# A change to a kernel

A Trainium2 kernel in raw Bass. Each change is traced through the code before it is run; then its result is given, and at the end why.

## The inputs

From the reference program:

~~~python
kernel_name = 'mk_sandwich_d1_jaxref_r4_e4b3e1'
~~~

The reference program's inputs, by name, type and shape:

~~~text
L0_attn_x: float32 [8, 512, 256]
L0_attn_W_qkv: float32 [768, 256]
L0_attn_W_o: float32 [256, 256]
L0_attn_W_LTM: float32 [16, 16, 16]
L0_attn_V_gs: float32 [16]
L0_attn_V_T0: float32 [16]
L0_attn_beta_tau: float32 [16]
L0_attn_beta_gm: float32 [16]
L0_attn_C_ch: float32 [16]
L0_attn_gamma: float32 [16]
L0_attn_alpha_ppd: float32 [1]
L0_attn_IC_threshold: float32 [1]
L0_ffn_W_fc: float32 [1024, 256]
L0_ffn_W_proj: float32 [256, 1024]
~~~

## The kernel

This version passes the check below. Parts that the changes do not touch are left out, as marked.

~~~python
from contextlib import ExitStack
import numpy as np
import concourse.bass as bass
from concourse import mybir
F32 = mybir.dt.float32
F32R = mybir.dt.float32r
BF16 = mybir.dt.bfloat16
ALU = mybir.AluOpType
ACT = mybir.ActivationFunctionType
AX = mybir.AxisListType
B, L, D, H, DK, F = 8, 512, 256, 16, 16, 1024
P = 128
KT = D // P
HALVES = KT
HH = H // HALVES
TILES = L // P
FT = F // P
GRP = 4
SLOTS = 16
HS = SLOTS // HALVES
NS = 4
NZ = 4
NV = 8
NU = 3
LN_EPS = 1e-5
STEPS, BETA, THRESHOLD = 5, 0.9, 1.0
def spike_count(y):
    mem, spikes = np.float32(0), 0
    for _ in range(STEPS):
        reset = np.float32(mem - np.float32(THRESHOLD) > 0)
        mem = np.float32(np.float32(BETA) * mem + y) - reset * np.float32(THRESHOLD)
        spikes += int(mem - np.float32(THRESHOLD) > 0)
    return spikes
def spike_drives():
    out = []
    for k in range(1, STEPS + 1):
        low, high = np.float32(0), np.float32(2)
        while np.nextafter(low, high, dtype=np.float32) < high:
            mid = np.float32((low + high) / 2)
            low, high = (mid, high) if spike_count(mid) < k else (low, mid)
        out.append(float(low))
    return out
DRIVES = spike_drives()
BELOW_ONE = float(np.nextafter(np.float32(1), np.float32(0)))
def step_features(s):
    j = s % HS
    first = j // 2 + 8 * (j % 2)
    return s // HS, (first, first + 4)
def build(nc, x, w_qkv, w_o, w_fc, w_proj, w_ltm, head_params, shared_params, ident, head_mask, pick, out):
    ctx = ExitStack()
    with ctx:
        def sb(name, shape, dt=F32):
            return ctx.enter_context(nc.sbuf_tensor(name, shape, dt))
        def ps(name, shape):
            return ctx.enter_context(nc.psum_tensor(name, shape, F32))
        def sem(name):
            return ctx.enter_context(nc.semaphore(name))
        wqkv_s = sb("wqkv_s", [P, 2, KT, 3 * D], F32R)
        wfc_s = sb("wfc_s", [P, 2, KT, F], F32R)
        wo_sb = sb("wo_sb", [P, HALVES, D])
        wproj_sb = sb("wproj_sb", [P, FT, D])
        ident_sb = sb("ident_sb", [P, P])
# ... lines 63 to 78 left out
        eps_sb = sb("eps_sb", [P, 2])
        ksum = sb("ksum", [P, KT, H])
        stats = [sb(f"stats{i}", [P, TILES, 6]) for i in range(4)]
        moments = [sb(f"moments{i}", [P, TILES, 2]) for i in range(4)]
        dev = [sb(f"dev{i}", [P, TILES]) for i in range(4)]
        rdev = [sb(f"rdev{i}", [P, TILES]) for i in range(4)]
# ... lines 85 to 97 left out
        v_rows = nc.dram_tensor("v_rows", (2 * HALVES, P, L), F32, kind="Internal").ap()
        state = sb("state", [P, NS, 2, L])
        prod = sb("prod", [P, NZ, 2, L])
        yt = sb("yt", [P, HALVES, L])
        oo = sb("oo", [P, TILES, D])
        x1 = [sb(f"x1_{i}", [P, TILES, D]) for i in range(2)]
        x1f = sb("x1f", [P, KT, L])
        x1t = sb("x1t", [P, 2, KT, L], F32R)
        hr = sb("hr", [P, 2, L])
        ht = sb("ht", [P, FT, L])
        yf = sb("yf", [P, TILES, D])
        spk = sb("spk", [P, TILES, D])
        sign = sb("sign", [P, 2, STEPS, 2, D], BF16)
        drive_sb = sb("drive_sb", [P, STEPS])
        ident_b = sb("ident_b", [P, P], BF16)
# ... lines 113 to 115 left out
        p_u = [ps(f"p_u{i}", [P, L]) for i in range(NU)]
        p_k = ps("p_k", [P, L])
        p_y = ps("p_y", [P, L])
        p_a = ps("p_a", [P, L])
        p_c = [ps(f"p_c{i}", [P, L]) for i in range(2)]
        S = {name: sem(name) for name in """
            x_in wv_in wkq_in params_in tables_in weights_in again_in out_done
            setup_ready setup_exp centred wv_high wv_low wk_high wk_low wq_high wq_low wide_high wide_low
            ones_ready wv_mean wv_centred wkq_mean wkq_centred wide_mean wide_centred wo_centred tables_done setup_step
            n1_stats n1_var n1_dev n1_step n1_done  xt_turned xt_done xt_high xt_low
            k_proj k_sq k_var k_dev k_rdev k_spread k_scale k_done k_bank  v_proj v_done  q_proj q_done
            v_out hebb_done state_done prod_done sum_done y_done
            o_proj o_done n2_stats n2_var n2_dev n2_step n2_done x1_done
            n3_stats n3_var n3_dev n3_step n3_done  x1_turned x1t_done x1t_high x1t_low
            up_done relu_done h_done down_done yf_done
            sign_done count_done spk_done n4_stats n4_var n4_dev n4_step n4_done res_done""".split()}
        v_in = [sem(f"v_in{i}") for i in range(NV)]
        def at(value):
            return max(value, 0) if isinstance(value, int) else value
        def run(iteration):
            iteration(0, True, False, False, True)
            iteration(1, True, True, False, True)
            iteration(2, True, True, True, True)
            for g in range(3, B - 1):
                iteration(g, True, True, True, True)
            iteration(B - 1, True, True, True, False)
            iteration(B, False, True, True, False)
            iteration(B + 1, False, False, True, False)
        def tokens(u):
            return slice(u * P, (u + 1) * P)
        def heads_inside(a):
            return a.rearrange("(h e) n -> e h n", e=DK)
        def heads_first(w):
            return w.rearrange("p (c h e) -> p c h e", h=HH, e=DK)
        def heads_last(w):
            return w.rearrange("p (c e h) -> p c h e", h=HH, e=DK)
        def by_tile(a, b):
            return a[b * L:(b + 1) * L, :].rearrange("(u p) d -> p u d", p=P)
        PASSES = ((0, 0), (0, 1), (1, 0))
        block = ctx.enter_context(nc.Block())
        @block.sync
        def _(sp):
            w_rows = w_qkv.rearrange("(t p) n -> p t n", p=P)
            sp.dma_start(xa[:, :, :], by_tile(x, 0)).then_inc(S["x_in"], 16)
            sp.dma_start(ident_sb[:, :], ident).then_inc(S["tables_in"], 16)
            sp.dma_start(wqkv_raw[:, :, 2 * D:3 * D], w_rows[:, :, 2 * D:3 * D]).then_inc(S["wv_in"], 16)
            sp.dma_start(wqkv_raw[:, :, 0:2 * D], w_rows[:, :, 0:2 * D]).then_inc(S["wkq_in"], 16)
            sp.dma_start(wfc_raw, w_fc.rearrange("(t p) n -> p t n", p=P)).then_inc(S["weights_in"], 16)
            sp.dma_start(wo_sb[:, :, :], w_o.rearrange("(t p) n -> p t n", p=P)).then_inc(S["weights_in"], 16)
            sp.dma_start(wproj_sb[:, :, :], w_proj.rearrange("(t p) n -> p t n", p=P)).then_inc(S["weights_in"], 16)
            def load_x(b):
                sp.wait_ge(S["xt_turned"], at(KT * b))
                sp.dma_start(xa[:, :, :], by_tile(x, b)).then_inc(S["x_in"], 16)
            def store_v(b, half):
                sp.wait_ge(S["v_done"], at(2 * b + half + 1))
                sp.dma_start(v_rows[(2 * b + half) % 4], vf[:, half, :]).then_inc(S["v_out"], 16)
            def spread_v(b, s):
                half, features = step_features(s)
                if s % HS == 0:
                    sp.wait_ge(S["v_out"], 16 * (2 * b + half + 1))
                for i, d in enumerate(features):
                    n = 2 * (SLOTS * b + s) + i
                    sp.wait_ge(S["hebb_done"], at(n - NV + 1))
                    rows = v_rows[(2 * b + half) % 4, d * HH:(d + 1) * HH, :]
                    sp.dma_start(vrep[:, n % NV, :], rows.unsqueeze(0).broadcast_to([DK, HH, L])).then_inc(
                        v_in[n % NV], 16)
            def store_out(b):
                sp.wait_ge(S["res_done"], at(b + 1))
                sp.dma_start(by_tile(out, b), x1[b % 2][:, :, :]).then_inc(S["out_done"], 16)
            def load_again(b):
                sp.wait_ge(S["out_done"], at(16 * (b - 1)))
                sp.dma_start(x1[b % 2][:, :, :], by_tile(x, b)).then_inc(S["again_in"], 16)
            load_x(1)
            store_v(0, 0)
            for g in range(B):
                for s in range(SLOTS):
                    spread_v(g, s)
                    if s == 4: store_v(g, 1)
                    if s == 2 and g >= 3: store_out(g - 3)
                    if s == 5 and g >= 1: load_again(g - 1)
                    if s == 13 and g < B - 1: store_v(g + 1, 0)
                    if s == 12 and g < B - 2: load_x(g + 2)
            store_out(B - 3)
            load_again(B - 1)
            store_out(B - 2)
            store_out(B - 1)
            sp.wait_ge(S["out_done"], at(16 * B))
        @block.tensor
        def _(pe):
            def turn_x(b, t):
                pe.wait_ge(S["k_done"], at(2 * b))
                pe.wait_ge(S["xt_done"], at(KT * b + t))
                pe.wait_ge(S["n1_done"], at(TILES * (b + 1)))
                for u in range(TILES):
                    last = pe.transpose(p_a[:, tokens(u)], xa[:, u, t * P:(t + 1) * P], ident_sb[:, :])
                last.then_inc(S["xt_turned"], 1)
            def project(b, first_col, done, bank=p_a):
                for t in range(KT):
                    for i, j in PASSES:
                        last = pe.matmul(bank[:, :], wqkv_s[:, i, t, first_col:first_col + P], xt[:, j, t, :],
                                         start=(t == i == j == 0), stop=(t == KT - 1 and i == 1))
                last.then_inc(S[done], 1)
            def project_v(b, half):
                pe.wait_ge(S["xt_low"], at(KT * (b + 1)))
                pe.wait_ge(S["k_done"], at(2 * b + half))
                project(b, 2 * D + half * P, "v_proj")
            def project_k(b, half):
                pe.wait_ge(S["v_done"], at(2 * b + half + 1))
                project(b, D + half * P, "k_proj")
            def project_q(b, half):
                pe.wait_ge(S["k_dev"], at(2 * b + half + 1))
                project(b, half * P, "q_proj")
            def key_variance(b, half):
                pe.wait_ge(S["k_sq"], at(2 * b + half + 1))
                for u in range(TILES):
                    last = pe.matmul(p_a[:, u * HH:(u + 1) * HH], ksq[:, u * P:(u + 1) * P], mean_sb[:, :],
                                     start=True, stop=True)
                last.then_inc(S["k_var"], 1)
            def key_scale(b, half):
                pe.wait_ge(S["k_spread"], at(2 * b + half + 1))
                pe.wait_ge(S["q_done"], at(2 * b + half + 1))
                for u in range(TILES):
                    scale = krx[:, u, :, :].rearrange("p e h -> p (e h)")
                    last = pe.transpose(p_a[:, tokens(u)], scale, ident_sb[:, :])
                last.then_inc(S["k_scale"], 1)
            def sums(b, m):
                half, dl = m // 4, m % 4
                if dl == 0:
                    pe.wait_ge(S["y_done"], at(2 * b + half))
                    pe.wait_ge(S["q_done"], at(2 * b + half + 1))
                    pe.matmul(p_y[:, :], wblk[:, half, :, :].rearrange("p d h -> p (d h)"), qf[:, half, :],
                              start=True, stop=False, skip_group_check=True)
                pe.wait_ge(S["prod_done"], at(SLOTS * b + 2 * m + 2))
                for grp in range(GRP):
                    s = 2 * m + grp // 2
                    last = pe.matmul(p_y[32 * grp:32 * grp + 32, :], summer[:, half, dl, grp, :],
                                     prod[:, s % NZ, grp % 2, :], start=False, stop=(dl == 3),
                                     skip_group_check=True)
                last.then_inc(S["sum_done"], 1)
            def project_out(b, t):
                pe.wait_ge(S["relu_done"], at(FT * b - 1 + t))
                pe.wait_ge(S["y_done"], at(2 * (b + 1)))
                for i in range(2):
                    for half in range(HALVES):
                        last = pe.matmul(p_c[(t + 1) % 2][:, i * D:(i + 1) * D], yt[:, half, tokens(2 * t + i)],
                                         wo_sb[:, half, :], start=(half == 0), stop=(half == HALVES - 1))
                last.then_inc(S["o_proj"], 1)
            def down(b, u, next_too):
                if u == 0: pe.wait_ge(S["h_done"], at(FT * (b + 1)))
                if u < 2 and next_too: pe.wait_ge(S["o_done"], at(2 * (b + 1) + u + 1))
                if u >= 2: pe.wait_ge(S["yf_done"], at(TILES * b + u - 1))
                for f in range(FT):
                    last = pe.matmul(p_c[(u + 1) % 2][:, 0:D], ht[:, f, tokens(u)], wproj_sb[:, f, :],
                                     start=(f == 0), stop=(f == FT - 1))
                last.then_inc(S["down_done"], 1)
            def count_spikes(b, pair):
                pe.wait_ge(S["sign_done"], at(2 * b + pair + 1))
                pe.wait_ge(S["yf_done"], at(TILES * b + 3 + pair))
                for j in range(STEPS):
                    last = pe.matmul(p_c[(pair + 1) % 2][:, :], ident_b[:, :], sign[:, pair, j, :, :],
                                     start=(j == 0), stop=(j == STEPS - 1))
                last.then_inc(S["count_done"], 1)
            def turn_x1(b, t):
                pe.wait_ge(S["n3_done"], at(TILES * (b + 1)))
                pe.wait_ge(S["o_done"], at(2 * (b + 1)))
                pe.wait_ge(S["spk_done"], at(2 * (b - 1) + t + 1))
                for u in range(TILES):
                    last = pe.transpose(p_c[(t + 1) % 2][:, tokens(u)], oo[:, u, t * P:(t + 1) * P], ident_sb[:, :])
                last.then_inc(S["x1_turned"], 1)
            def up(b, f):
                pe.wait_ge(S["x1t_low"], at(KT * (b + 1)))
                pe.wait_ge(S["relu_done"], at(FT * b + f - 1))
                for t in range(KT):
                    for i, j in PASSES:
                        last = pe.matmul(p_c[(f + 1) % 2][:, :], wfc_s[:, i, t, f * P:(f + 1) * P], x1t[:, j, t, :],
                                         start=(t == i == j == 0), stop=(t == KT - 1 and i == 1))
                last.then_inc(S["up_done"], 1)
            def column_means(bank, src, done):
                for t in range(KT):
                    last = pe.matmul(bank, ones_sb[:, :], src[:, t, :], start=(t == 0), stop=(t == KT - 1))
                last.then_inc(S[done], 1)
# ... lines 297 to 315 left out
            def iteration(g, now, before, two_before, after):
                b, b1, b2 = g + 1, g - 1, g - 2
                for s in range(SLOTS):
                    if g == 0 and s == 1:
                        pe.wait_ge(S["weights_in"], 48)
                        pe.wait_ge(S["v_done"], 1)
                        column_means(p_c[0][:, :], wfc_raw[:, :, 0:L], "wide_mean")
                        column_means(p_c[1][:, :], wfc_raw[:, :, L:F], "wide_mean")
                    if g == 1 and s == 1:
                        pe.wait_ge(S["wo_centred"], 1)
                        pe.wait_ge(S["wide_centred"], 2)
                    if g == 1 and s == 9: pe.wait_ge(S["wide_low"], 4)
                    if before and s in (0, 1): sums(b1, 6 + s)
                    if now and s >= 4 and s % 2 == 0: sums(g, (s - 4) // 2)
                    if now:
                        if s == 0: project_v(g, 1)
                        if s == 1: project_k(g, 1)
                        if s == 2: key_variance(g, 1)
                    if before and s == 2:
                        project_out(b1, 0)
                        project_out(b1, 1)
                    if now and s == 3: project_q(g, 1)
                    if now and s == 5: key_scale(g, 1)
                    if two_before and 3 <= s < 7: down(b2, s - 3, before)
                    if after:
                        if s in (6, 7): turn_x(b, s - 6)
                        if s == 10: project_v(b, 0)
                        if s == 11: project_k(b, 0)
                        if s == 12: key_variance(b, 0)
                        if s == 13: project_q(b, 0)
                        if s == 14: key_scale(b, 0)
                    if two_before and s in (8, 9): count_spikes(b2, s - 8)
                    if before and s == 9:
                        turn_x1(b1, 0)
                        turn_x1(b1, 1)
                    if before:
                        if s == 10: up(b1, 0)
                        if s in (11, 13):
                            up(b1, s - 10)
                            up(b1, s - 9)
                        if s == 14: up(b1, 5)
                        if s == 15:
                            up(b1, 6)
                            up(b1, 7)
            run(iteration)
        @block.scalar
        def _(act):
            act.dma_start(wt[:, :], heads_inside(w_ltm)).then_inc(S["params_in"], 16)
            act.dma_start(hp[:, :, :].rearrange("p n t -> p (n t)"),
                          heads_inside(head_params.rearrange("p n t -> p (n t)"))).then_inc(S["params_in"], 16)
            act.dma_start(shp[:, :], shared_params).then_inc(S["params_in"], 16)
            act.dma_start(mask_sb[:, :], heads_inside(head_mask)).then_inc(S["tables_in"], 16)
            act.wait_ge(S["setup_ready"], 1)
            nc.scalar.activation(zt[:, :], absv[:, :], ACT.Exp, scale=-1.0).then_inc(S["setup_exp"], 1)
            def deviation(n, b):
                act.wait_ge(S[f"n{n}_var"], at(b + 1))
                eps = eps_sb[:, 1:2] if n == 4 else eps_sb[:, 0:1]
                nc.scalar.activation(dev[n - 1][:, :], moments[n - 1][:, :, 1], ACT.Sqrt, bias=eps).then_inc(S[f"n{n}_dev"], 1)
            def norm(n, b, src, dst, used, count):
                act.wait_ge(S[f"n{n}_step"], at(b + 1))
                act.wait_ge(S[used], at(count))
                for u in range(TILES):
                    nc.scalar.activation(dst[:, u, :], src[:, u, :], ACT.Identity,
                                         scale=rdev[n - 1][:, u:u + 1]).then_inc(S[f"n{n}_done"], 1)
            def norm4(b):
                act.wait_ge(S["n4_step"], at(2 * (b + 1)))
                for u in range(TILES):
                    nc.scalar.activation(spk[:, u, :], spk[:, u, :], ACT.Identity, scale=rdev[3][:, u:u + 1],
                                         bias=nmr[:, u:u + 1]).then_inc(S["n4_done"], 1)
            def copy(src, dst, ready, count, done):
                act.wait_ge(S[ready], at(count))
                nc.scalar.copy(dst, src).then_inc(S[done], 1)
            def norm1(b):
                norm(1, b, xa, xa, "x_in", 16 * (b + 1))
            def copy_xt(b, t):
                act.wait_ge(S["xt_low"], at(KT * (b - 1) + t + 1))
                copy(p_a[:, :], xf[:, t, :], "xt_turned", KT * b + t + 1, "xt_done")
                copy(xf[:, t, :], xt[:, 0, t, :], "xt_done", KT * b + t + 1, "xt_high")
            def square_k(b, half):
                act.wait_ge(S["k_proj"], at(2 * b + half + 1))
                act.wait_ge(S["k_done"], at(2 * b + half))
                nc.scalar.copy(kc[:, :], p_a[:, :])
                nc.scalar.activation(ksq[:, :], p_a[:, :], ACT.Square).then_inc(S["k_sq"], 1)
            def key_deviation(b, half):
                act.wait_ge(S["k_var"], at(2 * b + half + 1))
                nc.scalar.activation(kdev[:, :], p_a[:, 0:TILES * HH], ACT.Sqrt, bias=eps_sb[:, 0:1]).then_inc(
                    S["k_dev"], 1)
            def spread_k(b, half):
                act.wait_ge(S["k_rdev"], at(2 * b + half + 1))
                act.wait_ge(S["k_scale"], at(2 * b + half))
                scale = krd[:, :].rearrange("p (u h) -> p u h", h=HH).unsqueeze(2)
                nc.scalar.copy(krx[:, :, :, :], scale.broadcast_to([P, TILES, DK, HH])).then_inc(S["k_spread"], 1)
            def copy_v(b, half):
                act.wait_ge(S["v_out"], at(16 * (2 * (b - 1) + half + 1)))
                copy(p_a[:, :], vf[:, half, :], "v_proj", 2 * b + half + 1, "v_done")
            def copy_key(b, half):
                act.wait_ge(S["hebb_done"], DK * (2 * b + half))
                copy(kf[:, :], p_k[:, :], "k_done", 2 * b + half + 1, "k_bank")
            def copy_q(b, half):
                act.wait_ge(S["prod_done"], at(SLOTS * (b - 1) + HS * (half + 1)))
                copy(p_a[:, :], qf[:, half, :], "q_proj", 2 * b + half + 1, "q_done")
            def copy_y(b, half):
                act.wait_ge(S["o_proj"], at(2 * b))
                copy(p_y[:, :], yt[:, half, :], "sum_done", HS * b + 4 * (half + 1), "y_done")
            def copy_o(b, t):
                act.wait_ge(S["x1_turned"], at(KT * b))
                copy(p_c[(t + 1) % 2][:, :], oo[:, 2 * t:2 * t + 2, :].rearrange("p u d -> p (u d)"), "o_proj",
                     2 * b + t + 1, "o_done")
            def copy_x1t(b, t):
                act.wait_ge(S["x1t_low"], at(KT * (b - 1) + t + 1))
                copy(p_c[(t + 1) % 2][:, :], x1f[:, t, :], "x1_turned", KT * b + t + 1, "x1t_done")
                copy(x1f[:, t, :], x1t[:, 0, t, :], "x1t_done", KT * b + t + 1, "x1t_high")
            def hidden(b, f):
                act.wait_ge(S["up_done"], at(FT * b + f + 1))
                act.wait_ge(S["h_done"], at(FT * b + f - 1))
                nc.scalar.activation(hr[:, f % 2, :], p_c[(f + 1) % 2][:, :], ACT.Relu).then_inc(S["relu_done"], 1)
                act.wait_ge(S["relu_done"], at(FT * b + f + 1))
                nc.scalar.activation(ht[:, f, :], hr[:, f % 2, :], ACT.Square).then_inc(S["h_done"], 1)
            def copy_yf(b, u):
                act.wait_ge(S["sign_done"], at(2 * (b - 1) + u // 2 + 1))
                copy(p_c[(u + 1) % 2][:, 0:D], yf[:, u, :], "down_done", TILES * b + u + 1, "yf_done")
            def signs(b, pair):
                act.wait_ge(S["yf_done"], at(TILES * b + 2 * (pair + 1)))
                act.wait_ge(S["count_done"], at(2 * (b - 1) + pair + 1))
                for j in range(STEPS):
                    last = nc.scalar.activation(sign[:, pair, j, :, :], yf[:, 2 * pair:2 * pair + 2, :], ACT.Sign,
                                                bias=drive_sb[:, j:j + 1], scale=BELOW_ONE)
                last.then_inc(S["sign_done"], 1)
            def copy_count(b, pair):
                act.wait_ge(S["res_done"], at(b))
                copy(p_c[(pair + 1) % 2][:, :], spk[:, 2 * pair:2 * pair + 2, :].rearrange("p u d -> p (u d)"),
                     "count_done", 2 * b + pair + 1, "spk_done")
# ... lines 448 to 469 left out
            def iteration(g, now, before, two_before, after):
                b, b1, b2 = g + 1, g - 1, g - 2
                for s in range(SLOTS):
                    if g == 0 and s == 4:
                        act.wait_ge(S["wide_centred"], 2)
                        nc.scalar.copy(wfc_s[:, 0, :, :], wfc_raw).then_inc(S["wide_high"], 1)
                    if s == 0:
                        if now and before: copy_key(g, 0)
# ... lines 478 to 508 left out
                        if now: copy_key(g, 1)
                        if after: copy_xt(b, 1)
                        if two_before: copy_yf(b2, 3)
                        if before: norm(3, b1, x1[b1 % 2], oo, "x1_done", b1 + 1)
                        if two_before: signs(b2, 1)
                    if s == 9:
                        if two_before:
                            copy_count(b2, 0)
                            copy_count(b2, 1)
                        if before:
                            copy_x1t(b1, 0)
                            copy_x1t(b1, 1)
                    if s == 10:
                        if after: copy_v(b, 0)
                        if before: hidden(b1, 0)
                    if s == 11:
                        if now: copy_y(g, 0)
                        if two_before: deviation(4, b2)
                        if after: square_k(b, 0)
                        if before:
                            hidden(b1, 1)
                            hidden(b1, 2)
                    if s == 12:
                        if after: key_deviation(b, 0)
                        if two_before: norm4(b2)
                    if s == 13:
                        if after:
                            copy_q(b, 0)
                            spread_k(b, 0)
                        if before:
                            hidden(b1, 3)
                            hidden(b1, 4)
                    if before and s == 15: hidden(b1, 5)
            run(iteration)
        @block.vector
        def _(dve):
            v = nc.vector
            steps = [0]
            def step(ins):
                steps[0] += 1
                ins.then_inc(S["setup_step"], 1)
                dve.wait_ge(S["setup_step"], steps[0])
            def statistics(n, b, src, ready, count):
                dve.wait_ge(S[ready], at(count))
                dve.wait_ge(S[f"n{n}_var"], at(b))
                for u in range(TILES):
                    last = v.bn_stats(stats[n - 1][:, u, :], src[:, u, :])
                last.then_inc(S[f"n{n}_stats"], 1)
                dve.wait_ge(S[f"n{n}_stats"], at(b + 1))
                dve.wait_ge(S[f"n{n}_step"], at(b if n < 4 else 2 * b))
                for u in range(TILES):
                    last = v.bn_aggr(moments[n - 1][:, u, :], stats[n - 1][:, u, :])
                last.then_inc(S[f"n{n}_var"], 1)
            def scales(n, b):
                dve.wait_ge(S[f"n{n}_dev"], at(b + 1))
                dve.wait_ge(S[f"n{n}_done"], at(TILES * b))
                v.reciprocal(rdev[n - 1][:, :], dev[n - 1][:, :]).then_inc(S[f"n{n}_step"], 1)
            def spike_offsets(b):
                dve.wait_ge(S["n4_step"], at(2 * b + 1))
                for u in range(TILES):
                    last = v.tensor_scalar(nmr[:, u:u + 1], moments[3][:, u, 0:1], rdev[3][:, u:u + 1], -1.0, ALU.mult,
                                           ALU.mult)
                last.then_inc(S["n4_step"], 1)
            def centre_wide(part):
                cols = slice(part * L, (part + 1) * L)
                dve.wait_ge(S["wide_mean"], part + 1)
                v.tensor_tensor(wfc_raw[:, :, cols], wfc_raw[:, :, cols],
                                p_c[part][:, :].unsqueeze(1).broadcast_to([P, KT, L]), ALU.subtract).then_inc(
                    S["wide_centred"], 1)
            def centre_out():
                dve.wait_ge(S["weights_in"], 48)
                step(v.tensor_reduce(osum[:, :], wo_sb[:, :, :], AX.X, ALU.add))
                step(v.tensor_scalar(osum[:, :], osum[:, :], 1.0 / D, None, ALU.mult))
                for half in range(HALVES):
                    last = v.tensor_scalar(wo_sb[:, half, :], wo_sb[:, half, :], osum[:, half:half + 1], None,
                                           ALU.subtract)
                last.then_inc(S["wo_centred"], 1)
            def key_reciprocal(b, half):
                dve.wait_ge(S["k_dev"], at(2 * b + half + 1))
                dve.wait_ge(S["k_spread"], at(2 * b + half))
                v.reciprocal(krd[:, :], kdev[:, :]).then_inc(S["k_rdev"], 1)
            def norm_k(b, half):
                dve.wait_ge(S["k_scale"], at(2 * b + half + 1))
                dve.wait_ge(S["k_bank"], at(2 * b + half))
                v.tensor_tensor(kf[:, :], p_a[:, :], kc[:, :], ALU.mult).then_inc(S["k_done"], 1)
            def hebbian(b, s, i):
                n = 2 * (SLOTS * b + s) + i
                dve.wait_ge(v_in[n % NV], 16 * (n // NV + 1))
                dve.wait_ge(S["state_done"], at(n - NU + 1))
                if s % HS == 0 and i == 0:
                    dve.wait_ge(S["k_bank"], at(2 * b + s // HS + 1))
                v.tensor_tensor(p_u[n % NU][:, :], vrep[:, n % NV, :], p_k[:, :], ALU.mult).then_inc(
                    S["hebb_done"], 1)
            def scan(b, s, i):
                half, features = step_features(s)
                r = half * DK + features[i]
                n = 2 * (SLOTS * b + s) + i
                dve.wait_ge(S["hebb_done"], n + 1)
                if i == 0:
                    dve.wait_ge(S["prod_done"], at(SLOTS * b + s + 1 - NS))
                v.tensor_tensor_scan(state[:, s % NS, i, :], ret[:, r:r + 1].broadcast_to([P, L]),
                                     p_u[n % NU][:, :], 0.0, ALU.mult, ALU.add).then_inc(S["state_done"], 1)
            v.memset(eps_sb[:, 0:1], LN_EPS)
            v.memset(eps_sb[:, 1:2], LN_EPS * (2 * STEPS) ** 2)
# ... lines 613 to 667 left out
            def low_weights(first_col, high, low):
                cols = slice(first_col, first_col + D)
                dve.wait_ge(S[high], 1)
                for t in range(KT):
                    last = v.tensor_tensor(heads_last(wqkv_s[:, 1, t, cols]), heads_first(wqkv_raw[:, t, cols]),
                                           heads_last(wqkv_s[:, 0, t, cols]).bitcast(F32), ALU.subtract)
                last.then_inc(S[low], 1)
# ... lines 675 to 679 left out
            step(v.tensor_tensor(t1[:, :], t1[:, :], t2[:, :], ALU.mult))
            dve.wait_ge(S["setup_exp"], 2)
            for half in range(HALVES):
                hs = slice(half * DK, (half + 1) * DK)
# ... lines 684 to 701 left out
            norm_k(0, 0)
            def iteration(g, now, before, two_before, after):
                b, b1, b2 = g + 1, g - 1, g - 2
                for s in range(SLOTS):
                    first = s % HS == 0
                    if now and not first: hebbian(g, s, 0)
                    if s > 0 and now: scan(g, s - 1, 1)
                    if s == 0 and before: scan(b1, SLOTS - 1, 1)
                    if after and s == 0: statistics(1, b, xa, "x_in", 16 * (b + 1))
                    if before and s == 8: scales(3, b1)
                    if now:
                        if first: hebbian(g, s, 0)
                        hebbian(g, s, 1)
                        scan(g, s, 0)
                    if g == 0 and s == 1: centre_out()
                    if g == 0 and s in (2, 3): centre_wide(s - 2)
                    if after and s == 2: scales(1, b)
                    if now and s == 4: key_reciprocal(g, 1)
                    if before and s == 4: statistics(2, b1, oo, "o_done", 2 * (b1 + 1))
                    if before and s == 5: scales(2, b1)
                    if now and s == 6: norm_k(g, 1)
                    if before and s == 7: statistics(3, b1, x1[b1 % 2], "x1_done", b1 + 1)
                    if two_before and s == 10: statistics(4, b2, spk, "spk_done", 2 * (b2 + 1))
                    if two_before and s == 12:
                        scales(4, b2)
                        spike_offsets(b2)
                    if after and s == 13: key_reciprocal(b, 0)
                    if after and s == 15: norm_k(b, 0)
            run(iteration)
        @block.gpsimd
        def _(pool):
            p = nc.gpsimd
            def read(b, s):
                pool.wait_ge(S["state_done"], at(2 * (SLOTS * b + s + 1)))
                pool.wait_ge(S["sum_done"], at(HS * b + s // 2 - 1))
                if s % HS == 0:
                    pool.wait_ge(S["q_done"], at(2 * b + s // HS + 1))
                p.tensor_tensor(prod[:, s % NZ, :, :], state[:, s % NS, :, :],
                                qf[:, s // HS, :].unsqueeze(1).broadcast_to([P, 2, L]), ALU.mult).then_inc(
                    S["prod_done"], 1)
            def add_attention(b):
                pool.wait_ge(S["n2_done"], at(TILES * (b + 1)))
                pool.wait_ge(S["again_in"], at(16 * (b + 1)))
                p.tensor_tensor(x1[b % 2][:, :, :], x1[b % 2][:, :, :], oo[:, :, :], ALU.add).then_inc(S["x1_done"], 1)
            def add_feed_forward(b):
                pool.wait_ge(S["n4_done"], at(TILES * (b + 1)))
                p.tensor_tensor(x1[b % 2][:, :, :], x1[b % 2][:, :, :], spk[:, :, :], ALU.add).then_inc(S["res_done"], 1)
            def rest(value, high, low, ready, count, done):
                pool.wait_ge(S[ready], at(count))
                p.tensor_tensor(low, value, high.bitcast(F32), ALU.subtract).then_inc(S[done], 1)
            def low_x(b, t):
                rest(xf[:, t, :], xt[:, 0, t, :], xt[:, 1, t, :], "xt_high", KT * b + t + 1, "xt_low")
            def low_x1(b, t):
                rest(x1f[:, t, :], x1t[:, 0, t, :], x1t[:, 1, t, :], "x1t_high", KT * b + t + 1, "x1t_low")
            low_x(0, 0)
            low_x(0, 1)
            def low_wide(t, part):
                cols = slice(part * L, (part + 1) * L)
                rest(wfc_raw[:, t, cols], wfc_s[:, 0, t, cols], wfc_s[:, 1, t, cols], "wide_high", 1, "wide_low")
            def iteration(g, now, before, two_before, after):
                b, b1, b2 = g + 1, g - 1, g - 2
                for s in range(SLOTS):
                    if s > 0 and now: read(g, s - 1)
                    if g == 0 and 6 <= s < 10: low_wide((s - 6) // 2, s % 2)
                    if s == 0 and before: read(b1, SLOTS - 1)
                    if before and s == 6: add_attention(b1)
                    if after and s in (7, 9): low_x(b, (s - 7) // 2)
                    if before and s == 10:
                        low_x1(b1, 0)
                        low_x1(b1, 1)
                    if two_before and s == 13: add_feed_forward(b2)
            run(iteration)
def constants():
    ident = np.eye(P, dtype=np.float32)
    head_of = np.arange(P) // DK
    head_mask = (head_of[:, None] == np.arange(HH)[None, :]).astype(np.float32)
    pick = np.zeros((P, DK, P), np.float32)
    for d in range(DK):
        pick[d * HH + head_of, d, np.arange(P)] = 1.0
    return ident, head_mask, pick
def kernel(**inputs):
    import concourse.bacc as _bacc
    from concourse import mybir as _mybir
    from concourse.bass_utils import run_bass_kernel_spmd as _run
    a = {k: np.asarray(v) for k, v in inputs.items()}
    def by_value_feature(w):
        return w.reshape(HALVES, HH, DK, -1).transpose(0, 2, 1, 3).reshape(D, -1)
    w_qkv = a["L0_attn_W_qkv"]
# ... lines 790 to 804 left out
    for name, value in given.items():
        value = np.ascontiguousarray(value)
        arrays[f"in_{name}"] = value
        args.append(nc.dram_tensor(f"in_{name}", value.shape, _mybir.dt.from_np(value.dtype),
                                   kind="ExternalInput").ap())
    out = nc.dram_tensor("out", (B * L, D), _mybir.dt.float32, kind="ExternalOutput").ap()
# ... lines 811 to 814 left out
~~~

## The check

Each version is built for the chip and then run in the instruction-level simulator with its race detector on. The run must end, and the outputs must be finite and agree with the reference within bounds. A version can fail by a data race, a semaphore race, a deadlock, NaN or inf, wrong values, a read of memory that it has not written, or a refusal by the build. The simulator fills memory that was never written with NaN and refuses most reads of bytes that still belong to an earlier tile. The race detector takes semaphore waits and drains, with what follows from them, as order. Queue order serves between TensorE's matmuls and transposes, except in the row-tile case below; on another engine it does not order a compute instruction's write after an earlier compute instruction's read, whatever the distance. It also counts as data races, when nothing orders them, two engines on one PSUM bank and 32-partition quadrant, reads included; two matmuls from different row tiles of one tiling mode into one bank and quadrant; and two Pool instructions in which different Q7 cores both read or both write the same 16 partitions, the cores being counted from each operand's start partition. A wait on an engine's compute instruction covers its earlier compute instructions. Most reads of SBUF or PSUM bytes last written under another tensor's name are refused, padding included.

## Change 1, to the kernel above

~~~diff
--- before.py
+++ after.py
@@ -128,7 +128,9 @@
             o_proj o_done n2_stats n2_var n2_dev n2_step n2_done x1_done
             n3_stats n3_var n3_dev n3_step n3_done  x1_turned x1t_done x1t_high x1t_low
             up_done relu_done h_done down_done yf_done
-            sign_done count_done spk_done n4_stats n4_var n4_dev n4_step n4_done res_done""".split()}
+            sign_done count_done spk_done n4_stats n4_var n4_dev n4_step n4_done res_done
+            tail_out tail_x1 tail_var2 tail_dev2 tail_var3 tail_dev3 tail_n3 tail_turned tail_high tail_low tail_up tail_relu tail_h
+            tail_down tail_yf tail_sign_a tail_sign_v tail_count tail_var4 tail_dev4 tail_res tail_step""".split()}
         v_in = [sem(f"v_in{i}") for i in range(NV)]
         def at(value):
             return max(value, 0) if isinstance(value, int) else value
@@ -139,8 +141,6 @@
             for g in range(3, B - 1):
                 iteration(g, True, True, True, True)
             iteration(B - 1, True, True, True, False)
-            iteration(B, False, True, True, False)
-            iteration(B + 1, False, False, True, False)
         def tokens(u):
             return slice(u * P, (u + 1) * P)
         def heads_inside(a):
@@ -151,6 +151,16 @@
             return w.rearrange("p (c e h) -> p c h e", h=HH, e=DK)
         def by_tile(a, b):
             return a[b * L:(b + 1) * L, :].rearrange("(u p) d -> p u d", p=P)
+        LAST = B - 1
+        ON_ACT = 2
+        def pair_cols(pair):
+            return slice(2 * pair * P, 2 * (pair + 1) * P)
+        def part(bank, i):
+            return bank[:, i * D:(i + 1) * D]
+        turn_bank = [p_a, p_y]
+        up_bank = [p_u[2], p_k, p_u[0], p_u[1]]
+        down_bank = [p_a, p_y, p_u[2], p_k]
+        count_bank = [p_c[0], p_c[1], p_u[0], p_u[1]]
         PASSES = ((0, 0), (0, 1), (1, 0))
         block = ctx.enter_context(nc.Block())
         @block.sync
@@ -198,8 +208,11 @@
             store_out(B - 3)
             load_again(B - 1)
             store_out(B - 2)
-            store_out(B - 1)
-            sp.wait_ge(S["out_done"], at(16 * B))
+            for u in range(TILES):
+                sp.wait_ge(S["tail_res"], u + 1)
+                row = LAST * L + u * P
+                sp.dma_start(out[row:row + P, :], x1[LAST % 2][:, u, :]).then_inc(S["out_done"], 16)
+            sp.wait_ge(S["out_done"], 16 * (LAST + TILES))
         @block.tensor
         def _(pe):
             def turn_x(b, t):
@@ -348,7 +361,7 @@
                     if before and s == 9:
                         turn_x1(b1, 0)
                         turn_x1(b1, 1)
-                    if before:
+                    if before and after:
                         if s == 10: up(b1, 0)
                         if s in (11, 13):
                             up(b1, s - 10)
@@ -357,7 +370,78 @@
                         if s == 15:
                             up(b1, 6)
                             up(b1, 7)
+                    if not after:
+                        if 10 <= s < 14:
+                            up(b1, 2 * (s - 10))
+                            up(b1, 2 * (s - 10) + 1)
+                        if s == 13: down(b1, 0, False)
+                        if s == 14: down(b1, 1, False)
+                        if s == 15: down(b1, 2, False)
             run(iteration)
+            def tail_out(pair):
+                pe.wait_ge(S["y_done"], 2 * B)
+                for i in range(2):
+                    for half in range(HALVES):
+                        last = pe.matmul(part(p_u[pair], i), yt[:, half, tokens(2 * pair + i)], wo_sb[:, half, :],
+                                         start=(half == 0), stop=(half == HALVES - 1))
+                last.then_inc(S["tail_out"], 1)
+            def tail_turn(pair):
+                pe.wait_ge(S["tail_n3"], pair + 1)
+                for t in range(KT):
+                    for i in range(2):
+                        last = pe.transpose(turn_bank[pair][:, tokens(2 * t + i)],
+                                            oo[:, 2 * pair + i, t * P:(t + 1) * P], ident_sb[:, :])
+                last.then_inc(S["tail_turned"], 1)
+            def tail_up(pair, fp):
+                n = 4 * pair + fp
+                pe.wait_ge(S["tail_low"], pair + 1)
+                pe.wait_ge(S["tail_h"], at(n - 3))
+                if n in (2, 3): pe.wait_ge(S["tail_x1"], n - 1)
+                for m in range(2):
+                    f = 2 * fp + m
+                    for t in range(KT):
+                        for i, j in PASSES:
+                            last = pe.matmul(part(up_bank[n % 4], m), wfc_s[:, i, t, f * P:(f + 1) * P],
+                                             x1t[:, j, t, pair_cols(pair)], start=(t == i == j == 0),
+                                             stop=(t == KT - 1 and i == 1))
+                last.then_inc(S["tail_up"], 1)
+            def tail_down(u):
+                pe.wait_ge(S["tail_h"], 4 * (u // 2 + 1))
+                for f in range(FT):
+                    last = pe.matmul(down_bank[u][:, 0:D], ht[:, f, tokens(u)], wproj_sb[:, f, :],
+                                     start=(f == 0), stop=(f == FT - 1))
+                last.then_inc(S["tail_down"], 1)
+            def tail_count(u):
+                pe.wait_ge(S["tail_sign_a"], u + 1)
+                pe.wait_ge(S["tail_sign_v"], u + 1)
+                pe.wait_ge(S["spk_done"], 2 * LAST)
+                for j in range(STEPS):
+                    last = pe.matmul(count_bank[u][:, 0:D], ident_b[:, :], sign[:, u // 2, j, u % 2, :],
+                                     start=(j == 0), stop=(j == STEPS - 1))
+                last.then_inc(S["tail_count"], 1)
+            sums(LAST, 6)
+            down(LAST - 1, 3, False)
+            count_spikes(LAST - 1, 0)
+            sums(LAST, 7)
+            tail_out(0)
+            tail_out(1)
+            count_spikes(LAST - 1, 1)
+            tail_turn(0)
+            tail_up(0, 0)
+            tail_up(0, 1)
+            tail_turn(1)
+            tail_up(0, 2)
+            tail_up(0, 3)
+            for fp in range(4):
+                tail_up(1, fp)
+            tail_down(0)
+            tail_down(1)
+            tail_count(0)
+            tail_down(2)
+            tail_count(1)
+            tail_down(3)
+            tail_count(2)
+            tail_count(3)
         @block.scalar
         def _(act):
             act.dma_start(wt[:, :], heads_inside(w_ltm)).then_inc(S["params_in"], 16)
@@ -521,25 +605,87 @@
                     if s == 10:
                         if after: copy_v(b, 0)
                         if before: hidden(b1, 0)
+                        if not after: hidden(b1, 1)
                     if s == 11:
                         if now: copy_y(g, 0)
                         if two_before: deviation(4, b2)
                         if after: square_k(b, 0)
-                        if before:
-                            hidden(b1, 1)
-                            hidden(b1, 2)
+                        if before and after: hidden(b1, 1)
+                        if before: hidden(b1, 2)
+                        if not after: hidden(b1, 3)
                     if s == 12:
+                        if not after:
+                            hidden(b1, 4)
+                            hidden(b1, 5)
                         if after: key_deviation(b, 0)
                         if two_before: norm4(b2)
                     if s == 13:
                         if after:
                             copy_q(b, 0)
                             spread_k(b, 0)
-                        if before:
+                        if before and after:
                             hidden(b1, 3)
                             hidden(b1, 4)
-                    if before and s == 15: hidden(b1, 5)
+                        if not after:
+                            hidden(b1, 6)
+                            hidden(b1, 7)
+                    if before and after and s == 15: hidden(b1, 5)
+                    if not after:
+                        if s == 14: copy_yf(b1, 0)
+                        if s == 15:
+                            copy_yf(b1, 1)
+                            signs(b1, 0)
             run(iteration)
+            def tail_deviation(n, first, count, number):
+                act.wait_ge(S[f"tail_var{n}"], number)
+                tiles = slice(first, first + count)
+                eps = eps_sb[:, 1:2] if n == 4 else eps_sb[:, 0:1]
+                nc.scalar.activation(dev[n - 1][:, tiles], moments[n - 1][:, tiles, 1], ACT.Sqrt, bias=eps).then_inc(
+                    S[f"tail_dev{n}"], 1)
+            def tail_high(pair):
+                act.wait_ge(S["tail_turned"], pair + 1)
+                nc.scalar.copy(x1t[:, 0, :, pair_cols(pair)],
+                               turn_bank[pair][:, :].rearrange("p (t l) -> p t l", t=KT)).then_inc(S["tail_high"], 1)
+            def tail_relu(n):
+                act.wait_ge(S["tail_up"], n + 1)
+                act.wait_ge(S["tail_h"], at(n - 1))
+                act.wait_ge(S["h_done"], FT * LAST)
+                nc.scalar.activation(hr[:, n % 2, :], up_bank[n % 4][:, :], ACT.Relu).then_inc(S["tail_relu"], 1)
+            def tail_signs(u):
+                act.wait_ge(S["sign_done"], 2 * LAST)
+                copy(down_bank[u][:, 0:D], yf[:, u, :], "tail_down", u + 1, "tail_yf")
+                act.wait_ge(S["tail_yf"], u + 1)
+                act.wait_ge(S["count_done"], 2 * LAST)
+                for j in range(ON_ACT):
+                    last = nc.scalar.activation(sign[:, u // 2, j, u % 2, :], yf[:, u, :], ACT.Sign,
+                                                bias=drive_sb[:, j:j + 1], scale=BELOW_ONE)
+                last.then_inc(S["tail_sign_a"], 1)
+            copy_yf(LAST - 1, 2)
+            copy_yf(LAST - 1, 3)
+            copy_y(LAST, 1)
+            signs(LAST - 1, 1)
+            tail_deviation(2, 0, 2, 1)
+            tail_deviation(3, 0, 2, 1)
+            tail_deviation(2, 2, 2, 2)
+            tail_high(0)
+            tail_deviation(3, 2, 2, 2)
+            copy_count(LAST - 1, 0)
+            copy_count(LAST - 1, 1)
+            tail_relu(0)
+            tail_relu(1)
+            tail_high(1)
+            for n in range(2, 8):
+                tail_relu(n)
+            deviation(4, LAST - 1)
+            norm4(LAST - 1)
+            tail_signs(0)
+            tail_signs(1)
+            tail_deviation(4, 0, 1, 1)
+            tail_signs(2)
+            tail_deviation(4, 1, 1, 2)
+            tail_signs(3)
+            tail_deviation(4, 2, 1, 3)
+            tail_deviation(4, 3, 1, 4)
         @block.vector
         def _(dve):
             v = nc.vector
@@ -728,6 +874,102 @@
                     if after and s == 13: key_reciprocal(b, 0)
                     if after and s == 15: norm_k(b, 0)
             run(iteration)
+            tail_steps = [0]
+            def tail_step(ins):
+                tail_steps[0] += 1
+                ins.then_inc(S["tail_step"], 1)
+                dve.wait_ge(S["tail_step"], tail_steps[0])
+            def tail_moments(n, first, count, srcs):
+                for u, src in zip(range(first, first + count), srcs):
+                    last = v.bn_stats(stats[n - 1][:, u, :], src)
+                tail_step(last)
+                for u in range(first, first + count):
+                    last = v.bn_aggr(moments[n - 1][:, u, :], stats[n - 1][:, u, :])
+                last.then_inc(S[f"tail_var{n}"], 1)
+            def tail_reciprocal(n, first, count, number):
+                dve.wait_ge(S[f"tail_dev{n}"], number)
+                tiles = slice(first, first + count)
+                tail_step(v.reciprocal(rdev[n - 1][:, tiles], dev[n - 1][:, tiles]))
+            def tail_attention_moments(pair):
+                dve.wait_ge(S["tail_out"], pair + 1)
+                dve.wait_ge(S["n2_var"], LAST)
+                tail_moments(2, 2 * pair, 2, [part(p_u[pair], i) for i in range(2)])
+            def tail_attention(pair):
+                dve.wait_ge(S["n2_done"], TILES * LAST)
+                tail_reciprocal(2, 2 * pair, 2, pair + 1)
+                dve.wait_ge(S["again_in"], 16 * B)
+                for i in range(2):
+                    u = 2 * pair + i
+                    last = v.scalar_tensor_tensor(x1[LAST % 2][:, u, :], part(p_u[pair], i), rdev[1][:, u:u + 1],
+                                                  x1[LAST % 2][:, u, :], ALU.mult, ALU.add)
+                last.then_inc(S["tail_x1"], 1)
+                dve.wait_ge(S["tail_x1"], pair + 1)
+                dve.wait_ge(S["n3_var"], LAST)
+                tail_moments(3, 2 * pair, 2, [x1[LAST % 2][:, 2 * pair + i, :] for i in range(2)])
+            def tail_norm3(pair):
+                dve.wait_ge(S["n3_done"], TILES * LAST)
+                tail_reciprocal(3, 2 * pair, 2, pair + 1)
+                dve.wait_ge(S["x1_turned"], KT * LAST)
+                for u in (2 * pair, 2 * pair + 1):
+                    last = v.tensor_scalar(oo[:, u, :], x1[LAST % 2][:, u, :], rdev[2][:, u:u + 1], None, ALU.mult)
+                last.then_inc(S["tail_n3"], 1)
+            def tail_low(pair):
+                dve.wait_ge(S["tail_high"], pair + 1)
+                dve.wait_ge(S["up_done"], FT * LAST)
+                v.tensor_tensor(x1t[:, 1, :, pair_cols(pair)],
+                                turn_bank[pair][:, :].rearrange("p (t l) -> p t l", t=KT),
+                                x1t[:, 0, :, pair_cols(pair)].bitcast(F32), ALU.subtract).then_inc(S["tail_low"], 1)
+            def tail_hidden(pair, fp):
+                n = 4 * pair + fp
+                dve.wait_ge(S["tail_relu"], n + 1)
+                dve.wait_ge(S["down_done"], TILES * LAST)
+                v.tensor_tensor(ht[:, 2 * fp:2 * fp + 2, pair_cols(pair)],
+                                up_bank[n % 4][:, :].rearrange("p (f l) -> p f l", f=2),
+                                hr[:, n % 2, :].rearrange("p (f l) -> p f l", f=2), ALU.mult).then_inc(S["tail_h"], 1)
+            def tail_signs(u):
+                dve.wait_ge(S["tail_yf"], u + 1)
+                dve.wait_ge(S["count_done"], 2 * LAST)
+                for j in range(ON_ACT, STEPS):
+                    last = v.tensor_scalar(sign[:, u // 2, j, u % 2, :], yf[:, u, :], DRIVES[j], 2.0,
+                                           ALU.is_gt, ALU.mult)
+                last.then_inc(S["tail_sign_v"], 1)
+            def tail_spikes(u):
+                dve.wait_ge(S["tail_count"], u + 1)
+                dve.wait_ge(S["n4_done"], TILES * LAST)
+                dve.wait_ge(S["res_done"], LAST)
+                counted = count_bank[u][:, 0:D]
+                tail_moments(4, u, 1, [counted])
+                tail_reciprocal(4, u, 1, u + 1)
+                tail_step(v.tensor_scalar(spk[:, u, :], counted, moments[3][:, u, 0:1], rdev[3][:, u:u + 1], ALU.subtract,
+                                          ALU.mult))
+                v.tensor_tensor(x1[LAST % 2][:, u, :], x1[LAST % 2][:, u, :], spk[:, u, :], ALU.add).then_inc(
+                    S["tail_res"], 1)
+            scan(LAST, SLOTS - 1, 1)
+            tail_attention_moments(0)
+            tail_attention(0)
+            tail_attention_moments(1)
+            tail_norm3(0)
+            tail_attention(1)
+            tail_low(0)
+            tail_norm3(1)
+            tail_hidden(0, 0)
+            tail_hidden(0, 1)
+            tail_low(1)
+            tail_hidden(0, 2)
+            tail_hidden(0, 3)
+            statistics(4, LAST - 1, spk, "spk_done", 2 * LAST)
+            for fp in range(4):
+                tail_hidden(1, fp)
+            scales(4, LAST - 1)
+            spike_offsets(LAST - 1)
+            tail_signs(0)
+            tail_signs(1)
+            tail_spikes(0)
+            tail_signs(2)
+            tail_spikes(1)
+            tail_signs(3)
+            tail_spikes(2)
+            tail_spikes(3)
         @block.gpsimd
         def _(pool):
             p = nc.gpsimd
@@ -771,6 +1013,8 @@
                         low_x1(b1, 1)
                     if two_before and s == 13: add_feed_forward(b2)
             run(iteration)
+            read(LAST, SLOTS - 1)
+            add_feed_forward(LAST - 1)
 def constants():
     ident = np.eye(P, dtype=np.float32)
     head_of = np.arange(P) // DK
~~~

### Trace

1. Hunks in order.
 - Names: 22 `tail_*` semaphores. The visible list goes from 96 (88 plus 8 `v_in`) to 118.
 - `run`: drops the iterations for g=8 and g=9.
 - Helpers: `part`, `pair_cols`, `turn_bank`, `up_bank`, `down_bank`, `count_bank` over existing banks.
 - Sync: the last store becomes four tile stores.
 - Tensor: with `not after` (g=7), the `up` calls move earlier and `down(6,0..2)` joins the loop. Then the tail.
 - Scalar: the same shift for `hidden`, plus `copy_yf(6,0..1)` and `signs(6,0)`. Then the tail.
 - Vector: the tail for block 7, plus block 6's norm 4.
 - Pool: the last `read` and `add_feed_forward(6)`.

2. What the removed iterations owed. Tensor: sums(7,6), sums(7,7), down(6,0..3), count_spikes(6,·); all present. Scalar: copy_yf(6,0..3), copy_y(7,1), signs(6,·), copy_count(6,·), deviation(4,6), norm4(6); present. Vector: scan(7,15,1), statistics(4,6), scales, spike_offsets; present. Pool: read(7,15), add_feed_forward(6); present. hidden(6,6) and hidden(6,7) now run at s=13. Scalar lines 478 to 508 are left out, so any further work there is not judged.

3. Does g=7 deadlock? `up(6,1)` at s=10 needs `relu_done` 48, already met. `up(6,4)` and `up(6,5)` need 51 and 52, from hidden(6,2) and hidden(6,3) at Scalar s=11. `up(6,7)` needs 54, from hidden(6,5) at s=12. `sums(7,4)` at s=12 needs `y_done` 15, from copy_y(7,0) at s=11, and `prod_done` 122, from read(7,9). `down(6,0)` needs `h_done` 56 from hidden(6,7), which sits behind norm4(5). That needs `n4_step` 12 from Vector s=12, whose scan needs `prod_done` 121, i.e. read(7,8), with `sum_done` 59. None of these depends on Tensor s=13.

4. Banks of the moved downs. down(6,0) writes p_c[1] and down(6,1) writes p_c[0], last read by the relus of f=6 and f=7; `h_done` 56 covers both. down(6,2) waits `yf_done` 25 and down(6,3) waits 26, the right readers. count_spikes(6,0) waits 27 and `sign_done` 13; count_spikes(6,1) waits 28 and 14.

5. `tail_out` overwrites p_u[0] and p_u[1]. Are all scans finished? `y_done` 16 needs `sum_done` 64, hence `prod_done` 128, hence `state_done` 256. All 256 scans are done. The two column groups in one bank run one after another, so the second start clears only a finished group's bits.

6. Attention on Vector. `stats[1]` is free at `n2_var` 7, `rdev[1]` at `n2_done` 28. `tail_step` orders bn_stats before bn_aggr, and the reciprocal before its use. `scalar_tensor_tensor` takes one PSUM tensor, one [P,1] scalar and one SBUF tensor: legal. It gives oo*rdev + x1, matching norm 2 with centred `wo_sb`. x1[1] arrives under `again_in` 128. That load is issued after `out_done` 96, and load 6 was consumed before res_done 6, so the total is unambiguous.

7. Scalar/Vector interleave. Vector: var2=1, needs dev2=1, var3=1, var2=2, needs dev3=1, n3=1, needs dev2=2, var3=2, then high 1. Scalar: dev2, dev3, dev2, tail_high(0), dev3. tail_high(0) needs tail_turn(0), which needs n3=1, produced already, and count_spikes(6,1), which needs signs(6,1), earlier on Scalar. The last dev3 needs var3=2, issued before tail_low(0). No cycle.

8. Is `oo` free in tail_norm3? Transposes: `x1_turned` 14. Pool's add: statistics(3,6) waited `x1_done` 7. Scalar's norm 3: `n3_done` 28. All closed.

9. Turn layout. `tokens(2 * t + i)` starts at 256t+128i, and `"p (t l)"` has l=256, so they agree. tail_high writes x1t after PE's later transposes, and `up_done` 56 guards the low half. p_a's last reader norm_k(7,1) precedes tail_n3 on Vector; p_y's reader is covered by `y_done` 16. The passing sums group on p_y is finished by then, so a fresh start there cuts into no open group.

10. `tail_up` reuse. n=0 uses p_u[2] and n=1 uses p_k, both idle after the scans and hebbians. n=2 and n=3 wait `tail_x1` 1 and 2, after the last reads of p_u[0] and p_u[1]. n=4 waits tail_h 1, n=7 waits 4, exactly the bank's previous reader. Relu n waits tail_h n-1, releasing hr[n%2]. ACT then DVE on one bank is ordered by tail_relu.
 `ht` gets x*relu(x), which is relu squared; `"p (f l)"` matches `part(bank, m)`. `down_done` 28 frees the old `ht`.

11. Could the middle stall? PE up 4 needs tail_low 2. Vector puts low(1) after hidden(0,1); Scalar puts high(1) after relu(1); PE puts turn(1) after up 1, needing n3=2, issued before hidden(0,0). statistics(4,6) needs spk_done 14, copied before relu(0). scales(4,6) follows hidden 7, and Scalar's deviation follows relu 7.

12. Downs. p_a and p_y at tail_h 4: low(1) lies before hidden(0,2) on Vector, so both banks have been read. p_u[2] and p_k wait tail_h 8, past n=4 and n=5.

13. Signs. Scalar writes j=0,1 as ±1; Vector writes j=2..4 as 0 or 2. Each threshold still contributes a step of 2; the constant shift leaves with the mean and does not change variance. `DRIVES` holds the largest value below k spikes, so strict `is_gt` is exact. Both writers wait `count_done` 14; the count waits both sign semaphores.

14. Final order. PE: down0, down1, count0, down2, count1, down3, count2, count3. Scalar: signs0, signs1, dev 0, signs2, dev 1, signs3, dev 2, dev 3. Vector: signs0, signs1, spikes0, signs2, spikes1, signs3, spikes2, spikes3. signs1 needs only down1, already issued before count0; spikes0 needs count0 and dev 0; signs3 needs down3, after count1. It progresses. Counts 2 and 3 use p_u[0] and p_u[1] after PE has waited tail_h 8; counts 0 and 1 use p_c after `spk_done` 14.

15. tail_spikes hazards. moments[3] and rdev[3] from block 6 are freed by `n4_done` 28. spk is freed from Pool by `res_done` 7. New moments are ordered through tail_dev4, rdev and spk by tail_step. dev[3] is rewritten only after tail_var4, later than scales(4,6). No same-engine gap remains.

16. Stores: each waits `tail_res` u+1 and reads its own tile. The total is 16*(7+4)=176, all eleven stores.

17. Does the name `part` clash? centre_wide and low_wide take it as a parameter, which is local. Vector lines 613 to 667 and 684 to 701 are left out; a loop variable of that name there cannot be judged.

18. Weighing: no fault was found. The riskiest new access is tail_up's reuse of p_u[0], closed by `if n in (2, 3): pe.wait_ge(S["tail_x1"], n - 1)`. The forecast is that the version should pass.

Verdict before the run: it passes the check (chance of passing: 84 in 100).

### Result

The version passed the check. It also gave the right result on a Trainium2 chip.

## Why change 1 passed

A near version failed with a data race:

~~~text
PsumBankConflict: PSUM bank conflict (core 0): DVE READ(p_a) and the earlier Activation READ(p_a) both use PSUM bank 5, partitions 0-31, and nothing orders them: the earlier instruction is Activation instruction #599 and engine DVE is only synchronized with Activation instructions through #594.
Prior Instruction I-4209 : ACT Activation wait:S[count_done]>=14 out=[dt.bfloat16@sign_set:[[5120, 128], [1, 256]]] in=[dt.float32@p_a_set:[[512, 128], [1, 256]], dt.float32@drive_sb_set:[[5, 128], [1, 1]], 0.9999999403953552, 0] func=ActivationFunctionType.Sign 
[cut]
~~~

From that version to this one:

~~~diff
--- before.py
+++ after.py
@@ -131,5 +131,5 @@
             sign_done count_done spk_done n4_stats n4_var n4_dev n4_step n4_done res_done
             tail_out tail_x1 tail_var2 tail_dev2 tail_var3 tail_dev3 tail_n3 tail_turned tail_high tail_low tail_up tail_relu tail_h
-            tail_down tail_sign_a tail_sign_v tail_count tail_var4 tail_dev4 tail_res tail_step""".split()}
+            tail_down tail_yf tail_sign_a tail_sign_v tail_count tail_var4 tail_dev4 tail_res tail_step""".split()}
         v_in = [sem(f"v_in{i}") for i in range(NV)]
         def at(value):
@@ -653,8 +653,10 @@
                 nc.scalar.activation(hr[:, n % 2, :], up_bank[n % 4][:, :], ACT.Relu).then_inc(S["tail_relu"], 1)
             def tail_signs(u):
-                act.wait_ge(S["tail_down"], u + 1)
+                act.wait_ge(S["sign_done"], 2 * LAST)
+                copy(down_bank[u][:, 0:D], yf[:, u, :], "tail_down", u + 1, "tail_yf")
+                act.wait_ge(S["tail_yf"], u + 1)
                 act.wait_ge(S["count_done"], 2 * LAST)
                 for j in range(ON_ACT):
-                    last = nc.scalar.activation(sign[:, u // 2, j, u % 2, :], down_bank[u][:, 0:D], ACT.Sign,
+                    last = nc.scalar.activation(sign[:, u // 2, j, u % 2, :], yf[:, u, :], ACT.Sign,
                                                 bias=drive_sb[:, j:j + 1], scale=BELOW_ONE)
                 last.then_inc(S["tail_sign_a"], 1)
@@ -926,8 +928,8 @@
                                 hr[:, n % 2, :].rearrange("p (f l) -> p f l", f=2), ALU.mult).then_inc(S["tail_h"], 1)
             def tail_signs(u):
-                dve.wait_ge(S["tail_down"], u + 1)
+                dve.wait_ge(S["tail_yf"], u + 1)
                 dve.wait_ge(S["count_done"], 2 * LAST)
                 for j in range(ON_ACT, STEPS):
-                    last = v.tensor_scalar(sign[:, u // 2, j, u % 2, :], down_bank[u][:, 0:D], DRIVES[j], 2.0,
+                    last = v.tensor_scalar(sign[:, u // 2, j, u % 2, :], yf[:, u, :], DRIVES[j], 2.0,
                                            ALU.is_gt, ALU.mult)
                 last.then_inc(S["tail_sign_v"], 1)
~~~

The riskiest place is the sign stage, where two engines need the same down-projection result. In this version only Scalar reads the bank: `copy(down_bank[u][:, 0:D], yf[:, u, :], "tail_down", u + 1, "tail_yf")`. Vector waits `dve.wait_ge(S["tail_yf"], u + 1)` and then reads `yf` in SBUF, as do Scalar's own Sign activations after their wait on `tail_yf`. Scalar's copy waits `tail_down`. PE issued that down after `tail_h` 4 or 8, so Vector's earlier reads of the bank are finished.

For the down result the near version waited only `tail_down` on both engines, and both read `down_bank[u][:, 0:D]`. Its message names a DVE read and an Activation read of `p_a`, which is `down_bank[0]`, in PSUM bank 5, partitions 0-31, ordered only through Activation #594 while the read is #599. The printed prior instruction is a Sign reading `p_a`. The DVE side is likely the `is_gt` `tensor_scalar` for u=0, since its line is cut.

The deciding rule stands in the check and in the Trainium skill's PSUM page: two engines on one bank and quadrant conflict, reads against reads included. The page measured ScalarE read with VectorE read raising the error on 20 of 20 executes, so the near version is a chip hazard too. No chip run of it is given here.

The trace in hindsight. The last sentence of step 3 is too broad: `hidden(6,7)` does need `up(6,7)`, which PE issues at its own s=13, but before `down(6,0)`, so there is still no deadlock. Steps 5, 7, 9, 10, 12 and 14 carry the forecast; their counts (`sum_done` 64, `state_done` 256, `tail_h` 1, 4 and 8) and the 118 visible semaphores of step 1 hold on recount. Step 13 covers the sign values and `count_done` 14, but never asks which engines read `down_bank[u]` after `tail_down`, nor names the copy into `yf` or its `sign_done` and `tail_yf` waits. That is where the near version broke. Step 18 names `p_u[0]` reuse as riskiest instead. The pass settles step 17's doubt about the name `part` in left-out lines, and step 2's about Scalar lines 478 to 508. The chip's right result is reported as well.

To carry over. When a change splits work on one PSUM result between ScalarE and VectorE, list every reader of the bank: two reads on one bank and quadrant need an order, or one engine must evacuate to SBUF and signal the other.
